# A change to a kernel

A Trainium2 kernel in raw Bass. Each change is traced through the code before it is run; then its result is given, and at the end why.

## The inputs

The reference program's inputs, by name, type and shape:

~~~text
x: float32 [8, 256, 512]
ctx_2048: float32 [8, 256, 512]
L0_attn_Wq: float32 [512, 512]
L0_attn_Wk: float32 [512, 128]
L0_attn_Wv: float32 [512, 128]
L0_attn_Wo: float32 [512, 512]
L0_xattn_Wq: float32 [512, 512]
L0_xattn_bq: float32 [512]
L0_xattn_Wk: float32 [512, 512]
L0_xattn_bk: float32 [512]
L0_xattn_Wv: float32 [512, 512]
L0_xattn_bv: float32 [512]
L0_xattn_Wo: float32 [512, 512]
L0_xattn_bo: float32 [512]
L0_ffn_gate_weight: float32 [64, 512]
L0_ffn_inv_mapping: int32 [8, 8]
L0_ffn_mask_up_W: float32 [8, 512, 8]
L0_ffn_gate_W: float32 [8, 352, 512]
L0_ffn_gate_qa: float32 [8, 8, 8, 512]
L0_ffn_gate_qb: float32 [8, 8, 352, 8]
L0_ffn_gate_scale: float32 [8, 352]
L0_ffn_up_W: float32 [8, 352, 512]
L0_ffn_up_qa: float32 [8, 8, 8, 512]
L0_ffn_up_qb: float32 [8, 8, 352, 8]
L0_ffn_up_scale: float32 [8, 352]
L0_ffn_down_W: float32 [8, 512, 352]
L0_ffn_down_qa: float32 [8, 8, 8, 352]
L0_ffn_down_qb: float32 [8, 8, 512, 8]
L0_ffn_down_scale: float32 [8, 512]
L0_ffn_sh_gate_W: float32 [704, 512]
L0_ffn_sh_up_W: float32 [704, 512]
L0_ffn_sh_down_W: float32 [512, 704]
~~~

## The kernel

This version passes the check below. Parts that the changes do not touch are left out, as marked.

~~~python
from contextlib import ExitStack
import concourse.bass as bass
from concourse import mybir
ALU = mybir.AluOpType
ACT = mybir.ActivationFunctionType
F32, F32R = mybir.dt.float32, mybir.dt.float32r
AX_X = mybir.AxisListType.X
P = 128
B, S, D = 8, 256, 512
T = B * S
NT = T // P
KC = D // P
TB = 512
NB = T // TB
F, K8, R8, I = 8, 8, 8, 352
# ... lines 16 to 24 left out
KV, G, HD = 4, 4, 32
NEG = -1e30
NH = KV * G
# ... lines 28 to 36 left out
        body(b, False, False)
    body(B - 1, False, True)
class Steps:
    def __init__(self, eng, sem, per, turn):
        self.eng, self.sem, self.per, self.turn, self.n = eng, sem, per, turn, 0
    def did(self, instruction):
        instruction.then_inc(self.sem, 1)
        self.n += 1
    def settle(self):
        self.eng.wait_ge(self.sem, self.turn * self.per + self.n)
    def close(self):
        assert self.n == self.per, self.n
def alone(eng, past):
    eng.sem_inc(past, 1)
class Splitter:
    def __init__(self, nc, ctx):
        self.nc = nc
        self.landed = [ctx.enter_context(nc.semaphore(f"weights_landed{n}")) for n in range(4)]
        self.loads = [0] * 4
        self.high, self.low = ctx.enter_context(nc.semaphore("split_high")), ctx.enter_context(nc.semaphore("split_low"))
        self.done = 0
    def split(self, loads, sync=None, gpsimd=None):
        nc, before = self.nc, self.done
        with ExitStack() as ctx:
            raws = [ctx.enter_context(nc.sbuf_tensor(f"land_{hi.tensor.name}", list(hi.shape), F32)) for _, hi, _ in loads]
            block = ctx.enter_context(nc.Block())
            for n in range(len(loads)):
                self.loads[n] += 1
            @block.sync
            def _(sp):
                for n, (src, _, _) in enumerate(loads):
                    sp.dma_start(raws[n][:], src).then_inc(self.landed[n], 16)
                if sync:
                    sync(sp)
            if gpsimd:
                block.gpsimd(gpsimd)
            @block.scalar
            def _(act):
                for n, (_, hi, _) in enumerate(loads):
                    act.wait_ge(self.landed[n], 16 * self.loads[n])
                    nc.scalar.activation(hi, raws[n][:], ACT.Copy).then_inc(self.high, 1)
            @block.vector
            def _(dve):
                for n, (_, hi, lo) in enumerate(loads):
                    dve.wait_ge(self.high, before + n + 1)
                    nc.vector.tensor_tensor(lo, raws[n][:], hi.bitcast(F32), ALU.subtract).then_inc(self.low, 1)
                dve.wait_ge(self.low, before + len(loads))
            self.done += len(loads)
def attention(nc, splitter, A, ident, bo, x2T, xtok):
    with ExitStack() as ctx:
        def sb(name, shape, dt=F32):
            return ctx.enter_context(nc.sbuf_tensor(name, shape, dt))
        def sem(name):
            return ctx.enter_context(nc.semaphore(name))
        WQH, WQL = sb("WQH", [P, KC, D], F32R), sb("WQL", [P, KC, D], F32R)
        WKH, WKL = sb("WKH", [P, KC, P], F32R), sb("WKL", [P, KC, P], F32R)
        WOH, WOL = sb("WOH", [P, G, D], F32R), sb("WOL", [P, G, D], F32R)
        wv = sb("wv_sb", [P, KC, P])
        identR = sb("identR", [P, P], F32R)
        mask_f = sb("mask_f", [P, KV, P + S])
        mask0, mask1 = sb("mask0", [P, KV, P], F32R), sb("mask1", [P, 2, S], F32R)
        xT, x_in = sb("xT_raw", [P, KC, S]), sb("x_raw", [P, 2, D])
        XH, XL = sb("aXH", [P, KC, S], F32R), sb("aXL", [P, KC, S], F32R)
        QH, QL = sb("QH", [P, G, S], F32R), sb("QL", [P, G, S], F32R)
        KH, KL = sb("KH", [P, KV, S], F32R), sb("KL", [P, KV, S], F32R)
        V = sb("V", [P, 2, P])
        p0, p1 = sb("p0", [P, 2, KV, P]), sb("p1", [P, 2, KV, S])
        PT = sb("PT", [P, 2, KV, 3 * P])
        OH, OL = sb("OH", [P, G, S], F32R), sb("OL", [P, G, S], F32R)
        nm, sums, rinv = (sb(n, [P, 2, 8]) for n in ("nm", "sums", "rinv"))
        xs = sb("xs", [P, 2, D])
        st, mv, ve, rstd, half = sb("st", [P, 2, 6]), sb("mv", [P, 2, 2]), sb("ve", [P, 2]), sb("rstd", [P, 2]), sb("half", [P, 2])
        s_ps = [ctx.enter_context(nc.psum_tensor(f"s_ps{i}", [P, 512], F32)) for i in range(3)]
        t_ps = [ctx.enter_context(nc.psum_tensor(f"t_ps{i}", [P, 4, P], F32)) for i in range(3)]
        j_ps = [ctx.enter_context(nc.psum_tensor(f"j_ps{i}", [P, 512], F32)) for i in range(2)]
        l_w, l_x, l_xt = sem("l_w"), sem("l_x"), sem("l_xt")
        consts, const_r, past = sem("consts"), sem("const_r"), sem("past")
        xh_rdy, xl_rdy = sem("a_xh"), sem("a_xl")
        proj_done, hi_rdy, lo_rdy, v_rdy = sem("proj_done"), sem("hi_rdy"), sem("lo_rdy"), sem("v_rdy")
        s_done, max_rdy, exp_done, rinv_rdy, norm_rdy = (sem(n) for n in ("s_done", "max_rdy", "exp_done", "rinv_rdy", "norm_rdy"))
        t_done, pt_act, pt_dve, o_done, oh_rdy, ol_rdy = (sem(n) for n in ("t_done", "pt_act", "pt_dve", "o_done", "oh_rdy", "ol_rdy"))
        wo_done, r_rdy, ve_rdy, rstd_rdy, xs_rdy, xt_done, xt_act, xt_dve, xtok_rdy = (
            sem(n) for n in ("wo_done", "r_rdy", "ve_rdy", "rstd_rdy", "xs_rdy", "xt_done", "xt_act", "xt_dve", "xtok_rdy"))
        dve_steps = sem("dve_steps")
        NPJ = G + 2
        U = 3
        SCALE = HD ** -0.5
        def first_loads(sp):
            sp.dma_start(xT[:], A["xT"][:, :, 0:S]).then_inc(l_xt, 16)
            sp.dma_start(x_in[:], A["x"][0:S, :].rearrange("(i p) n -> p i n", p=P)).then_inc(l_x, 16)
            sp.dma_start(wv[:], A["wv"]).then_inc(l_w, 16)
            sp.dma_start(bo[:], A["xbo"].partition_broadcast(P)).then_inc(l_w, 16)
        def constants(pool):
            nc.gpsimd.memset(mask_f[:], 0.0).then_inc(consts, 1)
            nc.gpsimd.memset(half[:], -0.5).then_inc(consts, 1)
            nc.gpsimd.memset(KH[:].bitcast(F32), 0.0).then_inc(consts, 1)
            nc.gpsimd.memset(KL[:].bitcast(F32), 0.0).then_inc(consts, 1)
            pool.wait_ge(consts, 1)
            nc.gpsimd.affine_select(out=mask_f[:, :, 0:P], in_=mask_f[:, :, 0:P], compare_op=ALU.is_ge, fill=NEG,
                                    base=0, pattern=[[0, KV], [-1, P]], channel_multiplier=1).then_inc(consts, 1)
            nc.gpsimd.affine_select(out=mask_f[:, 0:2, P:P + S], in_=mask_f[:, 0:2, P:P + S], compare_op=ALU.is_ge, fill=NEG,
                                    base=P, pattern=[[0, 2], [-1, S]], channel_multiplier=1).then_inc(consts, 1)
        splitter.split([(A["wk"], WKH[:], WKL[:]), (A["wq"], WQH[:], WQL[:]), (A["wo"], WOH[:], WOL[:])], first_loads, constants)
        block = ctx.enter_context(nc.Block())
        @block.sync
        def _(sp):
            def batch(b, first, last):
                if not last:
                    sp.wait_ge(proj_done, NPJ * (b + 1))
                    alone(sp, past)
                    sp.dma_start(xT[:], A["xT"][:, :, bass.ds((b + 1) * S, S)]).then_inc(l_xt, 16)
                    sp.wait_ge(r_rdy, 2 * (b + 1))
                    alone(sp, past)
                    sp.dma_start(x_in[:], A["x"][bass.ds((b + 1) * S, S), :].rearrange("(i p) n -> p i n", p=P)).then_inc(l_x, 16)
            over_batches(sp, batch)
        @block.gpsimd
        def _(pool):
            pool.wait_ge(l_w, 32)
            def rows_out(b):
                for i in range(2):
                    pool.wait_ge(xs_rdy, 2 * b + i + 1)
                    alone(pool, past)
                    nc.gpsimd.tensor_tensor(xtok[:, bass.ds(2 * b + i, 1), :], xs[:, i:i + 1, :], bo[:].unsqueeze(1),
                                            ALU.add).then_inc(xtok_rdy, 1)
            def batch(b, first, last):
                for g in range(G):
                    u = g % 2
                    pool.wait_ge(rinv_rdy, G * b + g + 1)
                    nc.gpsimd.tensor_tensor(p0[:, u], p0[:, u], rinv[:, u, 0:4].unsqueeze(2).to_broadcast([P, KV, P]), ALU.mult)
                    nc.gpsimd.tensor_tensor(p1[:, u], p1[:, u], rinv[:, u, 4:8].unsqueeze(2).to_broadcast([P, KV, S]),
                                            ALU.mult).then_inc(norm_rdy, 1)
                    if g == 1 and not first:
                        rows_out(b - 1)
                for i in range(2):
                    pool.wait_ge(ve_rdy, 2 * b + i + 1)
                    nc.gpsimd.tensor_tensor(rstd[:, i:i + 1], ve[:, i:i + 1], half[:, i:i + 1], ALU.pow).then_inc(rstd_rdy, 1)
                if last:
                    rows_out(b)
            over_batches(pool, batch)
        @block.scalar
        def _(act):
            copy = lambda out, src: nc.scalar.activation(out, src, ACT.Copy)
            def split_x(b):
                act.wait_ge(l_xt, 16 * (b + 1))
                after(act, proj_done, NPJ * b)
                copy(XH[:], xT[:]).then_inc(xh_rdy, 1)
            def k_high(b):
                act.wait_ge(proj_done, NPJ * b + 1)
                after(act, s_done, U * G * b)
                for kv in range(KV):
                    rows = slice(HD * kv, HD * kv + HD)
                    done = copy(KH[rows, kv, :], s_ps[0][rows, 0:S])
                done.then_inc(hi_rdy, 1)
            def q_high(b, g):
                act.wait_ge(proj_done, NPJ * b + g + 2)
                nc.scalar.activation(QH[:, g, :], s_ps[(g + 1) % 3][:, 0:S], ACT.Copy, scale=SCALE).then_inc(hi_rdy, 1)
            def v_copy(b):
                act.wait_ge(proj_done, NPJ * b + NPJ)
                copy(V[:].rearrange("p i v -> p (i v)"), j_ps[0][:, 0:S]).then_inc(v_rdy, 1)
            def exps(b, g):
                u = g % 2
                for unit, kvs in enumerate(((0, 1, 2, 3), (0, 1), (2, 3))):
                    act.wait_ge(max_rdy, U * (G * b + g) + unit + 1)
                    for kv in kvs:
                        n = kv if unit == 0 else 4 + kv
                        probs, keys = (p0, P) if unit == 0 else (p1, S)
                        at = (kv - kvs[0]) * keys
                        done = nc.scalar.activation(probs[:, u, kv, :], s_ps[unit][:, at:at + keys], ACT.Exp,
                                                    bias=nm[:, u, n:n + 1], accum_out=sums[:, u, n:n + 1])
                    done.then_inc(exp_done, 1)
            def pt_copy(b, g):
                act.wait_ge(t_done, G * b + g + 1)
                copy(PT[:, g % 2, :, 0:P], t_ps[0][:])
                copy(PT[:, g % 2, :, 2 * P:3 * P], t_ps[2][:]).then_inc(pt_act, 1)
            def o_copy(b, g):
                act.wait_ge(o_done, G * b + g + 1)
                copy(OH[:, g, :], j_ps[g % 2][:, 0:S]).then_inc(oh_rdy, 1)
            def features_out(b):
                for i in range(2):
                    act.wait_ge(xt_done, 2 * b + i + 1)
                    alone(act, past)
                    copy(x2T[:, 0:2, bass.ds(b * S + i * P, P)], t_ps[i][:, 0:2, :]).then_inc(xt_act, 1)
            act.wait_ge(consts, 6)
            copy(mask0[:], mask_f[:, :, 0:P]).then_inc(const_r, 1)
            copy(mask1[:], mask_f[:, 0:2, P:P + S]).then_inc(const_r, 1)
            copy(identR[:], ident[:]).then_inc(const_r, 1)
            split_x(0)
            k_high(0)
            for g in range(G):
# ... lines 226 to 257 left out
        def _(dve):
# ... lines 259 to 262 left out
            def k_low(b):
                dve.wait_ge(hi_rdy, (G + 1) * b + 1)
                for kv in range(KV):
                    rows = slice(HD * kv, HD * kv + HD)
                    done = sub(KL[rows, kv, :], s_ps[0][rows, 0:S], KH[rows, kv, :].bitcast(F32))
                done.then_inc(lo_rdy, 1)
            def q_low(b, g):
                dve.wait_ge(hi_rdy, (G + 1) * b + g + 2)
                nc.vector.scalar_tensor_tensor(QL[:, g, :], s_ps[(g + 1) % 3][:, 0:S], SCALE, QH[:, g, :].bitcast(F32),
                                               ALU.mult, ALU.subtract).then_inc(lo_rdy, 1)
            def maximum(b, g, unit):
                u = g % 2
                at, heads = ((0, 4), (4, 2), (6, 2))[unit]
                dve.wait_ge(s_done, U * (G * b + g) + unit + 1)
                nc.vector.tensor_reduce(nm[:, u, at:at + heads], s_ps[unit][:].rearrange("p (v s) -> p v s", v=heads), AX_X,
                                        ALU.max, negate=True).then_inc(max_rdy, 1)
            def reciprocals(b, g):
                u = g % 2
                dve.wait_ge(exp_done, U * (G * b + g + 1))
                nc.vector.reciprocal(rinv[:, u, :], sums[:, u, :]).then_inc(rinv_rdy, 1)
            def pt_copy(b, g):
                dve.wait_ge(t_done, G * b + g + 1)
                nc.vector.tensor_copy(PT[:, g % 2, :, P:2 * P], t_ps[1][:]).then_inc(pt_dve, 1)
            def o_low(b, g):
                dve.wait_ge(oh_rdy, G * b + g + 1)
# ... lines 288 to 293 left out
            def features_out(b):
                for i in range(2):
                    dve.wait_ge(xt_act, 2 * b + i + 1)
                    alone(dve, past)
# ... lines 298 to 300 left out
            for g in range(G):
                q_low(0, g)
            def batch(b, first, last):
                own = Steps(dve, dve_steps, 2 * 2, b)
                def maxima(g):
                    for unit in range(U):
                        maximum(b, g, unit)
                maximum(b, 0, 0)
                if not first:
                    norm_out(b - 1)
                maximum(b, 0, 1)
                maximum(b, 0, 2)
                if not first:
                    features_out(b - 1)
                reciprocals(b, 0)
                maxima(1)
                reciprocals(b, 1)
                pt_copy(b, 0)
                maxima(2)
                if not last:
                    split_x(b + 1)
                reciprocals(b, 2)
                o_low(b, 0)
                pt_copy(b, 1)
                maxima(3)
                reciprocals(b, 3)
                o_low(b, 1)
                pt_copy(b, 2)
                if not last:
                    k_low(b + 1)
                o_low(b, 2)
                if not last:
                    q_low(b + 1, 0)
                    q_low(b + 1, 1)
                pt_copy(b, 3)
                if not last:
                    q_low(b + 1, 2)
                    q_low(b + 1, 3)
                o_low(b, 3)
                dve.wait_ge(l_x, 16 * (b + 1))
                after(dve, xtok_rdy, 2 * b)
                for i in range(2):
                    dve.wait_ge(wo_done, 2 * b + i + 1)
                    nc.vector.tensor_tensor(xs[:, i, :], j_ps[i][:], x_in[:, i, :], ALU.add).then_inc(r_rdy, 1)
                    dve.wait_ge(r_rdy, 2 * b + i + 1)
                    own.did(nc.vector.bn_stats(st[:, i, :], xs[:, i, :]))
                    own.settle()
                    alone(dve, past)
                    own.did(nc.vector.bn_aggr(mv[:, i, :], st[:, i, :]))
                    own.settle()
                    nc.vector.tensor_scalar(ve[:, i:i + 1], mv[:, i, 1:2], EPS, None, ALU.add).then_inc(ve_rdy, 1)
                own.close()
                if last:
                    norm_out(b)
                    features_out(b)
            over_batches(dve, batch)
        @block.tensor
        def _(pe):
            mm = nc.tensor.matmul
            def three(out, wh, wl, xh, xl, first, last):
                mm(out, wh, xh, start=first, stop=False)
                mm(out, wh, xl, start=False, stop=False)
                return mm(out, wl, xh, start=False, stop=last)
            def keys(b):
                pe.wait_ge(xl_rdy, b + 1)
                after(pe, exp_done, U * (G * b - 1) + 1 if not isinstance(b, int) or b else 0)
                for k in range(KC):
                    done = three(s_ps[0][:, 0:S], WKH[:, k, :], WKL[:, k, :], XH[:, k, :], XL[:, k, :], k == 0, k == KC - 1)
                done.then_inc(proj_done, 1)
            def queries(b, g):
                if g < 2:
                    after(pe, exp_done, U * (G * b - 1) + g + 2 if not isinstance(b, int) or b else 0)
                else:
                    pe.wait_ge(lo_rdy, (G + 1) * b + g - 1)
                for k in range(KC):
                    c = slice(g * P, (g + 1) * P)
                    done = three(s_ps[(g + 1) % 3][:, 0:S], WQH[:, k, c], WQL[:, k, c], XH[:, k, :], XL[:, k, :], k == 0, k == KC - 1)
                done.then_inc(proj_done, 1)
            def vals(b):
                after(pe, r_rdy, 2 * b - 1)
                for i in range(2):
                    for k in range(KC):
                        done = mm(j_ps[0][:, i * P:(i + 1) * P], xT[:, k, i * P:(i + 1) * P], wv[:, k, :],
# ... lines 384 to 399 stand in the diff
                after(pe, pt_act, G * b + g)
                after(pe, pt_dve, G * b + g)
                if g == 0:
                    after(pe, xt_dve, 2 * b)
                for kv in range(KV):
                    nc.tensor.transpose(t_ps[0][:, kv, :], p0[:, u, kv, :], ident[:])
                    nc.tensor.transpose(t_ps[1][:, kv, :], p1[:, u, kv, 0:P], ident[:])
                    done = nc.tensor.transpose(t_ps[2][:, kv, :], p1[:, u, kv, P:S], ident[:])
                done.then_inc(t_done, 1)
            def values(b, g):
                u = g % 2
                pe.wait_ge(pt_act, G * b + g + 1)
                pe.wait_ge(pt_dve, G * b + g + 1)
                if g == 0:
                    pe.wait_ge(v_rdy, b + 1)
                if g < 2:
                    after(pe, r_rdy, 2 * b)
                else:
                    pe.wait_ge(ol_rdy, G * b + g - 1)
                for kv in range(KV):
                    mm(j_ps[g % 2][HD * kv:HD * kv + HD, 0:S], V[:, 0, HD * kv:HD * kv + HD], PT[:, u, kv, 0:S],
                       start=True, stop=False)
                for kv in range(KV):
                    done = mm(j_ps[g % 2][HD * kv:HD * kv + HD, P:S], V[:, 1, HD * kv:HD * kv + HD], PT[:, u, kv, S:S + P],
                              start=False, stop=True)
                done.then_inc(o_done, 1)
            def outputs(b):
                for i in range(2):
                    for g in range(G):
                        t = slice(i * P, (i + 1) * P)
                        if i == 0:
                            pe.wait_ge(ol_rdy, G * b + g + 1)
                        done = three(j_ps[i][:], OH[:, g, t], OL[:, g, t], WOH[:, g, :], WOL[:, g, :], g == 0, g == G - 1)
                    done.then_inc(wo_done, 1)
            def turn_rows(b):
                pe.wait_ge(pt_act, G * (b + 1))
                pe.wait_ge(pt_dve, G * (b + 1))
                for i in range(2):
                    pe.wait_ge(xs_rdy, 2 * b + i + 1)
                    for c in range(KC):
                        done = nc.tensor.transpose(t_ps[i][:, c, :], xs[:, i, c * P:(c + 1) * P], ident[:])
                    done.then_inc(xt_done, 1)
            pe.wait_ge(l_w, 32)
            pe.wait_ge(const_r, 3)
            keys(0)
            for g in range(G):
                queries(0, g)
            def batch(b, first, last):
                scores(b, 0)
                if not first:
                    turn_rows(b - 1)
                scores(b, 1)
                vals(b)
                turn(b, 0)
                scores(b, 2)
                values(b, 0)
                turn(b, 1)
                scores(b, 3)
                values(b, 1)
                turn(b, 2)
                if last:
                    values(b, 2)
                    turn(b, 3)
                    values(b, 3)
                else:
                    keys(b + 1)
                    values(b, 2)
                    queries(b + 1, 0)
                    queries(b + 1, 1)
                    turn(b, 3)
                    queries(b + 1, 2)
                    queries(b + 1, 3)
                    values(b, 3)
                outputs(b)
                if last:
                    turn_rows(b)
            over_batches(pe, batch)
def cross(nc, splitter, A, ident, x2T, xtok):
    with ExitStack() as ctx:
        def sb(name, shape, dt=F32):
            return ctx.enter_context(nc.sbuf_tensor(name, shape, dt))
        def sem(name):
            return ctx.enter_context(nc.semaphore(name))
# ... lines 483 to 487 left out
        apart_f, apart, identR = sb("apart_f", [P, 8, 2, NH]), sb("apart", [P, 8, 2, NH], F32R), sb("xidentR", [P, P], F32R)
        PB = sb("pb", [P, 32, 4, 2 * NH])
        l_c, l_b, consts, const_r = sem("l_c"), sem("l_b"), sem("x_consts"), sem("x_const_r")
# ... lines 491 to 511 left out
        VR, VT = sb("vr", [P, 2, NH, HD]), sb("xVT", [P, 32, HD])
        pr = sb("pr", [P, 4, 8, 32])
        top, sums, rinv = (sb("x" + n, [P, 4, 8]) for n in ("top", "sums", "rinv"))
# ... lines 515 to 520 left out
        past = sem("x_past")
        ch_rdy, cl_rdy, xh_rdy, xl_rdy = sem("x_ch"), sem("x_cl"), sem("x_xh"), sem("x_xl")
        proj_done, kt_rdy, vr_rdy, qt_rdy = sem("x_proj"), sem("x_kt"), sem("x_vr"), sem("x_qt")
        kb_rdy, vb_rdy, qb_rdy = sem("x_kb"), sem("x_vb"), sem("x_qb")
        s_done, max_rdy, sub_rdy, exp_done, sum_rdy, rinv_rdy, norm_rdy = (
            sem("x_" + n) for n in ("s_done", "max_rdy", "sub_rdy", "exp_done", "sum_rdy", "rinv_rdy", "norm_rdy"))
        vt_rdy, pb_rdy, o_done, oh_rdy, ol_rdy = (sem("x_" + n) for n in ("vt_rdy", "pb_rdy", "o_done", "oh_rdy", "ol_rdy"))
        wo_done, r_rdy, ve_rdy, rstd_rdy, xs_rdy, xt_done, xt_rdy, xtok_rdy = (
            sem("x_" + n) for n in ("wo_done", "r_rdy", "ve_rdy", "rstd_rdy", "xs_rdy", "xt_done", "xt_rdy", "xtok_rdy"))
        dve_steps = sem("x_dve_steps")
# ... lines 531 to 541 left out
        def _(sp):
            def context(b):
                sp.wait_ge(cl_rdy, b)
                alone(sp, past)
# ... lines 546 to 551 left out
        def _(pool):
# ... lines 553 to 562 left out
            def divide(b, w):
                pool.wait_ge(rinv_rdy, 2 * b + w + 1)
                part = slice(2 * w, 2 * w + 2)
# ... lines 566 to 570 left out
            def rows_out(b, i):
                pool.wait_ge(xs_rdy, 2 * b + i + 1)
                alone(pool, past)
# ... lines 574 to 605 left out
        def _(act):
# ... lines 607 to 611 left out
            def x_high(b):
                after(act, proj_done, NPJ * b)
                if not isinstance(b, int):
                    alone(act, past)
# ... lines 616 to 620 left out
            def exps(b, w):
                act.wait_ge(sub_rdy, 2 * b + w + 1)
                nc.scalar.activation(pr[:, 2 * w:2 * w + 2], pr[:, 2 * w:2 * w + 2], ACT.Exp).then_inc(exp_done, 1)
# ... lines 624 to 628 left out
            def features_out(b, i):
                act.wait_ge(xt_done, 2 * b + i + 1)
                alone(act, past)
# ... lines 632 to 634 left out
            copy(identR[:], ident[:]).then_inc(const_r, 1)
# ... lines 636 to 661 left out
        def _(dve):
# ... lines 663 to 666 left out
            def x_low(b):
                dve.wait_ge(xh_rdy, b + 1)
                if not isinstance(b, int):
                    alone(dve, past)
                sub(XL[:], x2T[:, :, bass.ds(b * S, S)], XH[:].bitcast(F32)).then_inc(xl_rdy, 1)
            def keys_turned(b, s):
                dve.wait_ge(proj_done, NPJ * b + s + 1)
                after(dve, s_done, b)
                nc.vector.transpose(TK[:, s], j_ps[s][:].rearrange("p (h d) -> p h d", h=NH)).then_inc(kt_rdy, 1)
            def queries_turned(b, s):
                dve.wait_ge(proj_done, NPJ * b + 4 + s + 1)
                after(dve, s_done, b)
# ... lines 679 to 683 left out
            def less_maxima(b, w):
                part = slice(2 * w, 2 * w + 2)
                dve.wait_ge(s_done, b + 1)
# ... lines 687 to 689 left out
            def reciprocals(b, w):
                part = slice(2 * w, 2 * w + 2)
                dve.wait_ge(exp_done, 2 * b + w + 1)
# ... lines 693 to 695 left out
            def probs_turned(b, w):
                dve.wait_ge(norm_rdy, 2 * b + w + 1)
                for g in range(4):
                    rows = slice(32 * g, 32 * g + 32)
                    done = nc.vector.transpose(PB[rows, 16 * w:16 * w + 16, g, :],
                                               pr[rows, 2 * w:2 * w + 2].rearrange("p k m h -> p (k m) h"))
# ... lines 702 to 707 left out
            def residual(b, i, own):
# ... lines 709 to 716 left out
                alone(dve, past)
# ... lines 718 to 733 left out
            def batch(b, first, last):
                own = Steps(dve, dve_steps, 4, b)
# ... lines 736 to 766 left out
        def _(pe):
            mm = nc.tensor.matmul
            def three(out, wh, wl, xh, xl, first, last):
                mm(out, wh, xh, start=first, stop=False)
                mm(out, wh, xl, start=False, stop=False)
                return mm(out, wl, xh, start=False, stop=last)
            def project(b, n):
# ... lines 774 to 780 left out
                elif n == 2:
                    after(pe, qt_rdy, 2 * b)
                elif n < 5:
# ... lines 784 to 788 left out
                t = slice(s * P, (s + 1) * P)
                for k in range(KC):
                    done = three(j_ps[n % 3][:], xh[:, k, t], xl[:, k, t], WH[w][:, k, :], WL[w][:, k, :], k == 0, k == KC - 1)
                done.then_inc(proj_done, 1)
            def scores(b):
                after(pe, sub_rdy, 2 * b)
                for k in range(4):
                    mm(so_ps[:, k, 0:S], identR[:], apart[:].rearrange("p m u h -> p (m u h)"), start=True, stop=False,
                       skip_group_check=True)
                pe.wait_ge(kb_rdy, 2 * (b + 1))
                pe.wait_ge(qb_rdy, 2 * (b + 1))
                alone(pe, past)
                for m in range(8):
                    for n in range(4):
                        for g in range(4):
                            k, rows = (n + g) % 4, slice(32 * g, 32 * g + 32)
                            done = mm(so_ps[rows, k, 32 * m:32 * m + 32], TQ[rows, :, :, 8 * k + m].rearrange("p s h -> p (s h)"),
                                      TK[rows, :, :, 8 * k + m].rearrange("p s h -> p (s h)"), start=False, stop=True,
                                      skip_group_check=True)
                done.then_inc(s_done, 1)
            def values(b):
# ... lines 810 to 812 left out
                alone(pe, past)
                for k in range(4):
                    for m in range(8):
                        t = 8 * k + m
                        for j in range(4):
                            out = so_ps[32 * j:32 * j + 32, k, S:2 * S].rearrange("p (x m) -> p x m", m=8)[:, :, m]
                            probs = PB[:, t].rearrange("p g (x j) -> p x g j", j=4)[:, :, :, j]
                            done = mm(out, VT[:, t, :], probs, start=True, stop=True, skip_group_check=True)
                done.then_inc(o_done, 1)
            def outputs(b, i, projected):
# ... lines 823 to 827 left out
                for k in range(KC):
                    done = three(j_ps[i][:], OH[:, i, k, :], OL[:, i, k, :], WOH[:, k, :], WOL[:, k, :], k == 0, k == KC - 1)
# ... lines 830 to 859 left out
class Landing:
    def __init__(self, nc, ctx, A):
        self.nc, self.A = nc, A
        self.gu = [ctx.enter_context(nc.sbuf_tensor(f"gu_raw{j}", [P, KC, 2, M], F32)) for j, M in enumerate(ITILES)]
# ... lines 864 to 867 left out
        at, M = KC * 2 * P * j, ITILES[j]
# ... lines 869 to 878 left out
def experts(nc, A, landing, ident, x2T, xtok, scal, soft_f, soft_hl):
    F32, F32R = mybir.dt.float32, mybir.dt.float32r
    with ExitStack() as ctx:
        def sb(name, shape, dt=F32):
            return ctx.enter_context(nc.sbuf_tensor(name, shape, dt))
        def sem(name):
            return ctx.enter_context(nc.semaphore(name))
        MUS = sb("MUS", [72, D], F32R)
        QAH, QAL = sb("QAH", [P, KC, P], F32R), sb("QAL", [P, KC, P], F32R)
        GUH = [sb(f"GUH{j}", [P, KC, 2, M], F32R) for j, M in enumerate(ITILES)]
        GUL = [sb(f"GUL{j}", [P, KC, 2, M], F32R) for j, M in enumerate(ITILES)]
# ... lines 890 to 905 left out
        with ExitStack() as router:
            def rt(name, shape, dt=F32):
                return router.enter_context(nc.sbuf_tensor(name, shape, dt))
# ... lines 909 to 927 left out
        l_mu, l_qa, l_qb, l_qd, l_db = (sem(n) for n in ("l_mu", "l_qa", "l_qb", "l_qd", "l_db"))
        l_wrep, l_ws = [sem(f"l_wrep{b}") for b in range(2)], [sem(f"l_ws{b}") for b in range(2)]
        qb_scaled, db_scaled = sem("qb_scaled"), sem("db_scaled")
        gu_hi, dw_hi, lr_hi = sem("gu_hi"), sem("dw_hi"), sem("lr_hi")
        w_gu, w_dw, w_mu, w_qa, w_qb, w_qd, w_db = (sem(n) for n in ("w_gu", "w_dw", "w_mu", "w_qa", "w_qb", "w_qd", "w_db"))
        pool_consts = sem("pool_consts")
        xe_done, qa_done, gu_done, qd_done, y_done = (sem(n) for n in ("xe_done", "qa_done", "gu_done", "qd_done", "y_done"))
        xe_rdy, xh_rdy, xl_rdy = sem("xe_rdy"), sem("xh_rdy"), sem("xl_rdy")
        low_rdy, gu2_hi, gu2_rdy, d_hi, d_rdy = (sem(n) for n in ("low_rdy", "gu2_hi", "gu2_rdy", "d_hi", "d_rdy"))
        lowd_rdy, lowd_sum, qd_read = sem("lowd_rdy"), sem("lowd_sum"), sem("qd_read")
        silu_rdy, h_rdy, hh_rdy, hl_rdy, y_added, sf_rdy = (sem(n) for n in ("silu_rdy", "h_rdy", "hh_rdy", "hl_rdy", "y_added", "sf_rdy"))
        stats, ve_rdy, rstd_rdy, out_rdy, stored = (sem("f_" + n) for n in ("stats", "ve_rdy", "rstd_rdy", "out_rdy", "stored"))
        l_gate, l_inv, gate_hi, gate_lo = (sem(n) for n in ("l_gate", "l_inv", "gate_hi", "gate_lo"))
        lg_done, lg_rdy, tok_done, tok_rdy = (sem("g_" + n) for n in ("lg_done", "lg_rdy", "tok_done", "tok_rdy"))
        ex_rdy, soft_e, wd_rdy, wdT_done, wdT_rdy, flat_done, flat_rdy = (
            sem("g_" + n) for n in ("ex_rdy", "soft_e", "wd_rdy", "wdT_done", "wdT_rdy", "flat_done", "flat_rdy"))
        z_rdy, z_exp, soft_rdy, sT_done, sT_rdy, sh_rdy, sl_rdy, soft_stored, g_steps = (
            sem("g_" + n) for n in ("z_rdy", "z_exp", "soft_rdy", "sT_done", "sT_rdy", "sh_rdy", "sl_rdy", "soft_stored", "steps"))
# ... lines 946 to 962 left out
        def _(sp):
# ... lines 964 to 990 left out
            def store_soft(h):
                toks = slice(h * 2 * TB, (h + 1) * 2 * TB)
# ... lines 993 to 1062 left out
        def _(act):
# ... lines 1064 to 1118 left out
            def body(e, routed, nxt):
                f = e - 2
                for tb in range(NB):
# ... lines 1122 to 1137 left out
                    for j, M in enumerate(ITILES):
# ... lines 1139 to 1187 left out
        def _(dve):
# ... lines 1189 to 1304 left out
            def body(e, routed, nxt):
# ... lines 1306 to 1309 left out
                for tb in range(NB):
# ... lines 1311 to 1339 left out
                    for j, M in enumerate(ITILES):
# ... lines 1341 to 1418 left out
        def _(pe):
            mm = nc.tensor.matmul
            def three(out, wh, wl, xh, xl, first, last):
                mm(out, wh, xh, start=first, stop=False)
                mm(out, wh, xl, start=False, stop=False)
                return mm(out, wl, xh, start=False, stop=last)
            def logits(tb):
                if tb == 0:
                    pe.wait_ge(gate_lo, 1)
                elif tb < NB - 1:
# ... lines 1429 to 1431 left out
                for k in range(KC):
                    for n, (w, x) in enumerate(((GH, XH), (GH, XL), (GL, XH), (GL, XL))):
                        last = mm(qa_ps[0:E, :], w[:, k, :], x[:, k, :], start=(k == 0 and n == 0), stop=(k == KC - 1 and n == 3))
# ... lines 1435 to 1445 left out
            def picked_turned(h, b):
# ... lines 1447 to 1449 left out
                elif b == 0:
# ... lines 1451 to 1454 left out
            def mapped(h):
# ... lines 1456 to 1460 left out
                for i in range(HN):
                    last = mm(qd_ps[:, i * E:(i + 1) * E], tT[:, i // 4, i % 4 * P:(i % 4 + 1) * P], sel[:], start=True, stop=True)
                last.then_inc(flat_done, 1)
            def soft_turned(h, b):
# ... lines 1465 to 1467 left out
                elif b == 0:
# ... lines 1469 to 1488 left out
            def XE(f, tb, at, k, routed):
# ... lines 1490 to 1492 left out
                mm(xe_ps(k, at, routed)[:], MUS[:, k * P:(k + 1) * P], ws[:, tb % 2, :],
                   start=True, stop=True).then_inc(xe_done, 1)
            def body(e, routed, nxt):
                f = e - 2
                for tb in range(NB):
# ... lines 1498 to 1501 left out
                    if routed:
# ... lines 1503 to 1508 left out
                        for k in range(KC):
                            last = three(qa_ps[:], QAH[:, k, :], QAL[:, k, :], XH[:, k, :], XL[:, k, :], k == 0, k == KC - 1)
# ... lines 1511 to 1513 left out
                    for j, M in enumerate(ITILES):
# ... lines 1515 to 1519 left out
                        for c in range(2):
                            for k in range(KC):
                                last = three(pair[b][c][0:M, :], GUH[j][:, k, c, :], GUL[j][:, k, c, :],
                                             XH[:, k, :], XL[:, k, :], k == 0, k == KC - 1 and not routed)
                        if routed:
# ... lines 1525 to 1527 left out
                            cols = slice(j * P, j * P + M)
                            for c, S2 in ((0, G2), (1, U2)):
                                mm(pair[b][c][0:M, :], QBH[:, c, cols], S2[:], start=False, stop=False)
                                last = mm(pair[b][c][0:M, :], QBL[:, c, cols], S2[:], start=False, stop=True)
# ... lines 1532 to 1538 left out
                    def down(i, js, first=False, stop=False):
                        out = rows_ps(i, routed)[:]
                        t = slice(i * P, (i + 1) * P)
                        if first and not routed:
                            after(pe, y_added, 4 * s + i - 1)
                        elif first and routed:
# ... lines 1545 to 1547 left out
                        for j in js:
                            M = ITILES[j]
                            pe.wait_ge(hl_rdy, NI * s + j + 1)
                            last = three(out, HH[0:M, j, t], HL[0:M, j, t], DWH[0:M, j, :], DWL[0:M, j, :],
                                         first and j == js[0], stop and j == js[-1])
                        return last
                    def tail(i):
                        t = slice(i * P, (i + 1) * P)
                        return three(rows_ps(i, True)[:], HH[:, NI - 1, t], HL[:, NI - 1, t], DWH[:, NI - 1, :], DWL[:, NI - 1, :], False, False)
                    def down_low(i):
                        t = slice(i * P, (i + 1) * P)
                        mm(rows_ps(i, True)[:], DL[:, t], DBB[:], start=False, stop=True).then_inc(y_done, 1)
# ... lines 1560 to 1565 left out
                    if routed:
# ... lines 1567 to 1571 left out
                        elif isinstance(n, int) and n == 0:
                            pe.wait_ge(flat_rdy, 2)
                        for j, M in enumerate(ITILES):
                            pe.wait_ge(hl_rdy, NI * s + j + 1)
                            mm(qd_ps[:], QD[0:M, j, :], HH[0:M, j, :], start=j == 0, stop=False)
                            last = mm(qd_ps[:], QD[0:M, j, :], HL[0:M, j, :], start=False, stop=j == NI - 1)
# ... lines 1578 to 1628 left out
def lay_out(inputs):
# ... lines 1630 to 1634 left out
    out = {
# ... lines 1636 to 1638 left out
        "wq": by_chunk(a["L0_attn_Wq"].reshape(D, KV, G, HD).transpose(0, 2, 1, 3).reshape(D, D)),
        "wk": by_chunk(a["L0_attn_Wk"]),
        "wv": by_chunk(a["L0_attn_Wv"]),
        "wo": by_chunk(a["L0_attn_Wo"].reshape(KV, G, HD, D).transpose(1, 0, 2, 3).reshape(D, D)),
        "xbqk": np.stack([a["L0_xattn_b" + n].reshape(NH, HD) for n in "qk"]).transpose(2, 0, 1),
# ... lines 1644 to 1653 left out
    out["gu"] = np.concatenate([pair[..., j * P:j * P + m].reshape(2 + F, P, -1) for j, m in enumerate(ITILES)], axis=2)
# ... lines 1655 to 1673 left out
~~~

## The check

Each version is built for the chip and then run in the instruction-level simulator with its race detector on. The run must end, and the outputs must be finite and agree with the reference within bounds. A version can fail by a data race, a semaphore race, a deadlock, NaN or inf, wrong values, a read of memory that it has not written, or a refusal by the build. The simulator fills memory that was never written with NaN and refuses most reads of bytes that still belong to an earlier tile.

## Change 1, to the kernel above

~~~diff
--- before.py
+++ after.py
@@ -384,16 +384,25 @@
                                   start=(k == 0), stop=(k == KC - 1), skip_group_check=True)
                 done.then_inc(proj_done, 1)
             def scores(b, g):
-                for unit, i, kv, keys, m in ((0, 0, slice(0, 4), slice(0, P), mask0), (1, 1, slice(0, 2), slice(0, S), mask1),
-                                             (2, 1, slice(2, 4), slice(0, S), mask1)):
-                    if g >= 1:
-                        pe.wait_ge(exp_done, U * (G * b + g - 1) + unit + 1)
-                    elif unit == 0:
-                        pe.wait_ge(lo_rdy, (G + 1) * (b + 1))
-                    q = slice(i * P, (i + 1) * P)
-                    out = s_ps[unit][:].rearrange("p (v s) -> p v s", v=4 if unit == 0 else 2)
-                    three(out, QH[:, g, q], QL[:, g, q], KH[:, kv, keys], KL[:, kv, keys], True, False)
-                    mm(out, identR[:], m[:], start=False, stop=True).then_inc(s_done, 1)
+                if g >= 1:
+                    pe.wait_ge(exp_done, U * (G * b + g - 1) + 1)
+                else:
+                    pe.wait_ge(lo_rdy, (G + 1) * (b + 1))
+                out = s_ps[0][:].rearrange("p (v s) -> p v s", v=4)
+                three(out, QH[:, g, 0:P], QL[:, g, 0:P], KH[:, :, 0:P], KL[:, :, 0:P], True, False)
+                mm(out, identR[:], mask0[:], start=False, stop=True).then_inc(s_done, 1)
+                if g >= 1:
+                    pe.wait_ge(exp_done, U * (G * b + g - 1) + U)
+                alone(pe, past)
+                for half_kv in range(2):
+                    for n, (Q, K) in enumerate(((QH, KH), (QL, KH), (QH, KL))):
+                        for kv in (half_kv, half_kv + 2):
+                            rows = slice(HD * kv, HD * kv + HD)
+                            mm(s_ps[1 + kv // 2][:, kv % 2 * S:(kv % 2 + 1) * S], Q[rows, g, P:S], K[rows, kv, :],
+                               start=n == 0, stop=False, skip_group_check=True)
+                for unit in (1, 2):
+                    mm(s_ps[unit][:].rearrange("p (v s) -> p v s", v=2), identR[:], mask1[:], start=False, stop=True,
+                       skip_group_check=True).then_inc(s_done, 1)
             def turn(b, g):
                 u = g % 2
                 pe.wait_ge(norm_rdy, G * b + g + 1)
~~~

### Trace

1. The diff has one hunk, inside `scores(b, g)` on the tensor engine, in this order:
 - The wait for unit 0 becomes `exp_done` at `U*(G*b+g-1)+1`, or `lo_rdy` at `(G+1)*(b+1)` when g is 0.
 - Unit 0 is written out by hand into `s_ps[0]` with `KH[:, :, 0:P]`, `KL[:, :, 0:P]` and `mask0`.
 - Units 1 and 2 share one wait, `exp_done` at `U*(G*b+g-1)+U`, followed by a new `alone(pe, past)`.
 - Twelve small matmuls replace the two `three` calls. Each uses 32 rows of `Q` and `K` and writes 256 columns of `s_ps[1]` or `s_ps[2]`.
 - Two mask matmuls follow, each with `start=False` over a full `s_ps[unit]`, and each increments `s_done`.

2. Unit 0. The old slices were kv 0:4, keys 0:P and q 0:P. The new `KH[:, :, 0:P]` has KV = 4, so the operands are identical. The accumulation is `three(..., True, False)` and then the mask with `stop=True`. The whole 512-column bank is started once by its first matmul and added to by the other three. This unit is unchanged.

3. Waits on `exp_done`. Could a bank be overwritten before ScalarE has read it? For b=0, g=1 the first wait is 3*0+1 = 1 (unit 0 of group 0 read), and the second is 3 (all three units read). For b=0, g=3 they are 7 and 9. For b=7, g=2 they are 3*29+1 = 88 and 90. `exps` increments once per unit in order, so 90 covers the reads of `s_ps[1]` and `s_ps[2]`. The VectorE maxima come earlier in the same chain, since `exps` waits on `max_rdy`. For g=0 the `lo_rdy` wait of 5*(b+1) covers every `q_low` read of the three banks, and the earlier exponentials were awaited by `keys` and `queries`. The banks are free.

4. Could the later, stronger wait close a cycle? Before g=1, PE waits for three exponentials of g=0. Those need three `s_done` increments, all attached to matmuls already issued. Unit 2 of group 0 does not depend on anything in group 1. No cycle appears in the printed chain; ScalarE's batch order stands in left-out lines.

5. `s_done` counts. Each call still makes three increments: unit 0, then unit 1, then unit 2. `maximum` waits for `U*(G*b+g)+unit+1`. Matmuls complete in program order, so the value for unit 1 arrives after the unit 1 mask matmul, which follows all of that bank's small matmuls. The counts agree.

6. `alone(pe, past)` executes `eng.sem_inc(past, 1)`. Does anything wait on `past`? The printed uses of it only increment. The name is created in `attention` and is in scope, so it holds up no wait shown.

7. Operands of the small matmuls. For kv=3, `rows` is 96:128, the stationary `Q[96:128, g, P:S]` is [32, 128] and the moving `K[96:128, 3, :]` is [32, 256]. Both start in the same partition strip, and the output is [128, 256]. `k_high` and `k_low` write exactly `KH[rows, kv, :]` and `KL[rows, kv, :]`, and the remaining partitions were memset to zero. Contracting over only those 32 rows therefore gives the same product as before. The terms QH·KH, QL·KH and QH·KL match `three`. Shapes and the data read are right.

8. Which columns belong to which head? kv=0 goes to `s_ps[1]` columns 0:256, kv=1 to `s_ps[1]` 256:512, kv=2 to `s_ps[2]` 0:256, and kv=3 to `s_ps[2]` 256:512. `exps` reads unit 1 as kvs (0, 1) at offsets 0 and 256, and unit 2 as (2, 3). The placement matches.

9. Flags in one bank. `s_ps[1]` is [P, 512] fp32, which is 2 KiB and hence one whole bank. Does the second head's start harm the first? Its writes, in program order, run as follows:
 - half_kv=0, n=0: kv 0, `start=True`, columns 0:256. Bits are cleared over the bank, then set on 0:256.
 - n=1 and n=2: kv 0, `start=False`, and both add. Columns 0:256 hold the full score.
 - half_kv=1, n=0: kv 1, `start=True`, columns 256:512. The Trainium skill's PSUM page says a matmul with `first_mm` clears the bits of the entire 2 KiB bank over the quadrants it writes, whichever columns it writes. All four quadrants are written, so the bits on 0:256 are now clear while the data stays. Bits on 256:512 are set.
 - n=1 and n=2: kv 1 adds on 256:512.
 - Mask: `start=False` over 0:512. On 256:512 the bits are set, so the mask is added. On 0:256 the bits are clear, so the mask overwrites the score.

 Afterwards head 0 holds just `mask1`: 0 where permitted and -1e30 elsewhere. `s_ps[2]` goes the same way for kv 2. `skip_group_check=True` on these matmuls does not restore any bits.

10. Does this stay finite? Rows 128:255 of kv 0 and kv 2 get a maximum of 0, exponentials of 1 on permitted keys and 0 elsewhere, and sums from 129 to 256. The result is uniform attention, finite and unlike the reference, for every g and every b.

11. Row tiles. The order around the half change is kv 0 (bank 1, strip 0), kv 2 (bank 2, strip 2), kv 1 (bank 1, strip 1). Different strips can run concurrently, and the skill warns that two row tiles must not write one bank and quadrant together. Here kv 0 n=2 and kv 1 n=0 write the same bank and all the same quadrants with one matmul between them and no wait. The `half_kv` loop separates neighbours only. Overlap is a real hazard on the chip; whether the race detector treats two matmuls of one queue as unordered is not shown. In `cross`, neighbouring strips write different quadrants, so that code does not settle it.

12. Weighing: the cleared bits in step 9 occur on every schedule and in every call, while the collision of step 11 depends on overlap and on the detector. The waits, counts and shapes hold. The forecast is finite but wrong attention for heads kv 0 and kv 2 on the second half of the rows, with a PSUM bank conflict between row tiles as the second possibility.

Verdict before the run: it gives wrong values (chance of passing: 9 in 100).

### Result

The version failed with a data race.

~~~text
PsumBankConflict: PSUM bank conflict (core 0): PE WRITE(s_ps1) and the earlier PE WRITE(s_ps1) both use PSUM bank 1, partitions 0-31, and nothing orders them: the earlier instruction is PE instruction #69 and engine PE is only synchronized with PE instructions through #60. PSUM collision: two Tensor Engine matmuls from different row tiles (stationary operands at SBUF partitions 0 and 32, tiling mode 32x128) write the same PSUM bank quadrant (partitions 0-127 and 0-127) without ordering. The PE array runs different row tiles of one tiling mode concurrently; on trn2 this is NRT error 1004 (PSUM_COLLISION) at 4 or more fp32 columns per matmul and silently wrong sums at 1-2 columns.
Prior Instruction I-1090 :  PE Matmult out=[dt.float32@s_ps1_set:[[512, 128], [1, 256]]] in=[dt.float32r@KL_set:[[1024, 32], [1, 256]], dt.float32r@QH_set+128:[[1024, 32], [1, 128]]] start_tensor_calc=False stop_tensor_calc=False tile_size=(32, 128) tile_position=(0, 0) 
Current Instruction I-1092 :  PE Matmult out=[dt.float32@s_ps1_set+256:[[512, 128], [1, 256]]] in=[dt.float32r@KH_set+33024:[[1024, 32], [1, 256]], dt.float32r@QH_set+32896:[[1024, 32], [1, 128]]] start_tensor_calc=True stop_tensor_calc=False tile_size=(32, 128) tile_position=(32, 0) 
~~~

## Trying a fix

Step 11 found this: I-1090 is kv 0's QH·KL matmul on strip 0, I-1092 kv 1's first on strip 32, both into bank 1. A completion wait must separate the halves, also for kv 2 and 3. Step 9's second start needs removing too.

~~~diff
--- before.py
+++ after.py
@@ -118,5 +118,5 @@
         wo_done, r_rdy, ve_rdy, rstd_rdy, xs_rdy, xt_done, xt_act, xt_dve, xtok_rdy = (
             sem(n) for n in ("wo_done", "r_rdy", "ve_rdy", "rstd_rdy", "xs_rdy", "xt_done", "xt_act", "xt_dve", "xtok_rdy"))
-        dve_steps = sem("dve_steps")
+        dve_steps, half_done = sem("dve_steps"), sem("half_done")
         NPJ = G + 2
         U = 3
@@ -396,9 +396,14 @@
                 alone(pe, past)
                 for half_kv in range(2):
+                    if half_kv == 1:
+                        pe.wait_ge(half_done, 2 * (G * b + g + 1))
+                        alone(pe, past)
                     for n, (Q, K) in enumerate(((QH, KH), (QL, KH), (QH, KL))):
                         for kv in (half_kv, half_kv + 2):
                             rows = slice(HD * kv, HD * kv + HD)
-                            mm(s_ps[1 + kv // 2][:, kv % 2 * S:(kv % 2 + 1) * S], Q[rows, g, P:S], K[rows, kv, :],
-                               start=n == 0, stop=False, skip_group_check=True)
+                            done = mm(s_ps[1 + kv // 2][:, kv % 2 * S:(kv % 2 + 1) * S], Q[rows, g, P:S], K[rows, kv, :],
+                                      start=n == 0 and half_kv == 0, stop=False, skip_group_check=True)
+                            if half_kv == 0 and n == 2:
+                                done.then_inc(half_done, 1)
                 for unit in (1, 2):
                     mm(s_ps[unit][:].rearrange("p (v s) -> p v s", v=2), identR[:], mask1[:], start=False, stop=True,
~~~

Two increments per call match the target 2 * (G * b + g + 1), and both come from matmuls issued before the wait, so it cannot deadlock. Kv 1 and kv 3 find cleared bits, overwrite their columns and leave kv 0 and kv 2 marked, so the mask adds everywhere. The main risk is the unguarded step from 32-row tiles to the full-array mask matmul; the message limits the collision to one tiling mode, which favours a pass. Chance of passing: 84 in 100.

The patched version passed the check.

The pass confirms that the completion wait and the single start per bank suffice together; neither was run alone, so the start edit is not proven by a run of its own, and the patched version was not run on a chip. The patch cures the fault. It gives up overlap between the two halves. Within each bank that had to go; the shared count also makes kv 1 wait for kv 2, whose matmuls write the other bank and did not need that order. The patch keeps the pairing of kv 0 with kv 2 and of kv 1 with kv 3.

## Why change 1 failed

The rule is in the message and in the Trainium skill's PSUM page: software must order TensorE writes from different row tiles of one tiling mode into one bank and quadrant. Before the change every matmul of `attention` contracted over all 128 rows, so no such tiles existed there. The page reports error 1004 on trn2 at 4 or more columns; these write 256, so a chip can be harmed wherever they overlap.

The trace in hindsight. Step 11 named the right pair, "kv 0 n=2 and kv 1 n=0", and then set it aside: "whether the race detector treats two matmuls of one queue as unordered is not shown". Step 12 built on that, saying the collision "depends on overlap and on the detector". The skill page already makes ordering between row tiles software's task, and the code has no wait between these matmuls. The pair is therefore unordered whatever the timing, and it occurs in the first call, before any output is compared.

Step 11 is right that `cross` does not settle the matter: in the printed loop of its `scores`, `rows` selects both the operand strip and the output quadrant, so no two strips meet in one quadrant at all.

Step 9's second fault, `start=n == 0` for kv 1 and kv 3 clearing the bank's bits, follows from the skill page, but no run showed its wrong values: the failing version stopped at the conflict, and the patched version has `start=n == 0 and half_kv == 0`.

To carry over. When a TensorE contraction is cut into row tiles, list the row tile, bank and quadrants of each matmul; two different row tiles of one tiling mode that write one bank and quadrant need a completion wait or an explicit drain between them, even on one queue and at disjoint columns.
